# A change to a kernel

A Trainium2 kernel in raw Bass. Each change is traced through the code before it is run; then its result is given, and at the end why.

## The inputs

From the reference program:

~~~python
kernel_name = 'mk_prb_d1_jaxref_1024_081cb2'
def setup_inputs(seed: int = 0):
    np.random.seed(seed)
    _w = jnp.asarray
    def _L0_attn_setup():
        import jax, jax.numpy as jnp
        import numpy as np
        import math
        B, T, C = (2, 2048, 1024)
        H = 16
        D = C // H
        def alibi_slopes(n_heads):
            start = 2.0 ** (-2.0 ** (-(math.log2(n_heads) - 3)))
            return jnp.asarray([start * start ** i for i in range(n_heads)], dtype=jnp.float32)
        key = jax.random.key(seed)
        ks = jax.random.split(key, 6)
        x = jax.random.normal(ks[0], (B, T, C), dtype=jnp.float32)
        W_attn = jax.random.normal(ks[1], (C, 3 * C), dtype=jnp.float32) * 0.02
        b_attn = jnp.zeros((3 * C,), dtype=jnp.float32)
        W_proj = jax.random.normal(ks[2], (C, C), dtype=jnp.float32) * 0.02
        b_proj = jnp.zeros((C,), dtype=jnp.float32)
        temperature = jnp.ones((1,), dtype=jnp.float32) * 2.0
        return {'x': x, 'W_attn': W_attn, 'b_attn': b_attn, 'W_proj': W_proj, 'b_proj': b_proj, 'temperature': temperature}
    _L0_attn_in = _L0_attn_setup()
    def _L0_ffn_setup():
        import jax, jax.numpy as jnp
        import numpy as np
        DIM = 1024
        HIDDEN = 3072
        SCALE = 1.0 / 127.0
        def _dequant(w_int, dtype):
            return w_int.astype(dtype) * jnp.asarray(SCALE, dtype)
        key = jax.random.key(seed)
        k_x, k_g, k_u, k_d = jax.random.split(key, 4)
        x = jax.random.normal(k_x, (4, 2048, DIM), dtype=jnp.float32)
        w_gate = jax.random.randint(k_g, (HIDDEN, DIM), -127, 128, dtype=jnp.int32)
        w_up = jax.random.randint(k_u, (HIDDEN, DIM), -127, 128, dtype=jnp.int32)
        w_down = jax.random.randint(k_d, (DIM, HIDDEN), -127, 128, dtype=jnp.int32)
        return {'x': x, 'w_gate': w_gate, 'w_up': w_up, 'w_down': w_down}
    _L0_ffn_in = _L0_ffn_setup()
    _d = {
        "L0_attn_x": _L0_attn_in["x"],
        "L0_attn_W_attn": _L0_attn_in["W_attn"],
        "L0_attn_b_attn": _L0_attn_in["b_attn"],
        "L0_attn_W_proj": _L0_attn_in["W_proj"],
        "L0_attn_b_proj": _L0_attn_in["b_proj"],
        "L0_attn_temperature": _L0_attn_in["temperature"],
        "L0_ffn_w_gate": _L0_ffn_in["w_gate"],
        "L0_ffn_w_up": _L0_ffn_in["w_up"],
        "L0_ffn_w_down": _L0_ffn_in["w_down"],
    }
    _x0 = _d["L0_attn_x"]
    _d["L0_attn_x"] = jax.random.normal(jax.random.fold_in(jax.random.key(seed), 1), (8, 2048, 1024), dtype=_x0.dtype)
    del _x0
    return _d
~~~

## The kernel

This version passes the check below. Parts that the changes do not touch are left out, as marked.

~~~python
import contextlib
import math
import numpy as np
import ml_dtypes
import concourse.bass as bass
import concourse.mybir as mybir
from concourse.bass_utils import run_bass_kernel_spmd
from concourse.alu_op_type import AluOpType
F32 = mybir.dt.float32
BF16 = mybir.dt.bfloat16
I32 = mybir.dt.int32
AF = mybir.ActivationFunctionType
AX = mybir.AxisListType
BF = ml_dtypes.bfloat16
C = 1024
H = 16
HID = 3072
DC = C // 128
HCN = HID // 128
HCP = HCN // 2
NHP = H // 2
VW = 65
VS = 16 * 2 * VW
NU = 8 * NHP
LAG = 3
NF_ATT = 88
SEMS = (
    "l_id", "l_const", "l_x0", "l_x1", "l_x2", "l_x3", "l_wv0", "l_wv1", "l_wv2", "l_wv3", "l_wq", "l_st",
    "l_bp", "l_lw0", "l_lw1", "l_lw2", "s_h0", "s_h1", "s_h2", "s_h3",
    "l_ta0", "l_ta1", "l_ta2", "l_tb0", "l_tb1", "l_tb2", "l_yt0", "l_yt1",
    "l_hb0", "l_hb1", "l_hc", "l_xr0", "l_xr1", "s_out0", "s_out1",
    "g_set", "g_th", "g_s", "g_gu", "g_wq", "g_wd", "g_lw", "g_xr",
    "v_t", "v_cbq", "v_ln", "v_xn", "v_mx", "v_rc", "v_y", "v_h", "v_out",
    "a_sd", "a_xe", "a_cv", "a_cq", "a_v", "a_k", "a_e", "a_th", "a_g", "a_yb", "a_lw", "a_t",
    "p_xT", "p_v", "p_qk", "p_s", "p_av", "p_g", "p_u", "p_d", "p_dl",
)
NT = 16
NTB = 4
NF = NTB * HCN
def unit_of(n):
    p, x = divmod(n, 8)
    return p, x, x if p % 2 == 0 else 7 - x
def y_block(p, tt):
    j = tt if tt < 8 else 15 - tt
    x = j if p % 2 == 0 else 7 - j
    return 2 * x + (1 if tt < 8 else 0)
def batch_of(k):
    n, b = divmod(k, 3)
    j = unit_of(n)[2]
    if b == 0:
        return n, 15 - j, 0, 1024
    if b == 1:
        return n, 15 - j, 1024, (8 - j) * 128
    return n, j, 0, (j + 1) * 128
NSB = 3 * NU
NST = 3 * (NU + LAG)
def rows_at(k):
    n, b = divmod(k, 3)
    n -= LAG
    if n < 0 or n >= NU:
        return []
    return [[(n, 0)], [(n, 1), (n, 2), (n, 3)], []][b]
def qk_at(k):
    n, b = divmod(k, 3)
    p, x, _ = unit_of(n)
    return (p + 1, x) if b == 0 and n < NU - 8 else None
def gate_up_plan():
    room = []
    for k in range(NST):
        if k < NSB:
            t = 2 * (295 + 1.06 * batch_of(k)[3])
        else:
            t = 1500.0
        for n, r in rows_at(k):
            j = unit_of(n)[2]
            t -= 30 * ((16 - j) if r < 2 else (j + 1))
        if qk_at(k) is not None:
            t -= 8 * 216
        room.append(t)
    total = NF_ATT * 16 * 216
    lo, hi = -10000.0, 10000.0
    for _ in range(60):
        mid = (lo + hi) / 2
        if sum(max(0.0, x + mid) for x in room) < total:
            lo = mid
        else:
            hi = mid
    done, out = 0.0, []
    for x in room:
        done += max(0.0, x + hi)
        out.append(min(NF_ATT * 16, int(done / 216 + 0.5)))
    out[-1] = NF_ATT * 16
    return out
FM = gate_up_plan()
GU = [("g", 0)]
for _f in range(1, NF):
    GU += [("g", _f), ("u", _f - 1)]
GU.append(("u", NF - 1))
def gu_of(f):
    if f < NF_ATT:
        return f // 4, f % 4
    f -= NF_ATT
    return HCN - 2 + f % 4 // 2, f // 4 * 2 + f % 2
def v_at(i):
    if i == 1:
        return [(0, 0), (1, 0)]
    at = [(i - 1, 0)] if 3 <= i <= NT else []
    if 11 <= i <= NT:
        at += [(2 * (i - 11), 1), (2 * (i - 11) + 1, 1)]
    if i == NT + 1:
        at += [(tt, 1) for tt in range(12, NT)]
    return at
def qk0_at(i):
    return i // 4 - 1 if i % 4 == 1 and 5 <= i else None
def products():
    out = []
    for i in range(NT + 2):
        for tt, half in v_at(i):
# ... lines 119 to 128 left out
MADE = products()
PLACE = {what: s for s, what in enumerate(MADE)}
V_ORDER = {what: n for n, what in enumerate(w for w in MADE if w[0] == "v")}
def ended(k, what):
    m0 = FM[k - 1] if k else 0
    return [GU[m // 8][1] for m in range(m0, FM[k]) if m % 8 == 7 and GU[m // 8][0] == what]
def ended_late(what):
    return [GU[m // 8][1] for m in range(NF_ATT * 16, NF * 16) if m % 8 == 7 and GU[m // 8][0] == what]
def extra_loads():
    out = {}
    for p in range(2, NHP):
        f = FM[24 * (p - 2)] // 16 + 1 if p > 2 else 6
        f = f + (2 - f) % 4
        out[f] = ("q", p)
    f = FM[24 * 7] // 16 + 1
    f = f + (2 - f) % 4
    for c in range(3):
        out[f + 4 * c] = ("d", c)
    return out
EXTRA = extra_loads()
def staged_loads():
    out = [("g", 0), ("g", 1), ("q", 1), ("g", 2)]
    for f in range(NF):
        if f % 4 == 0 and f // 4 >= 1:
            if f + 2 in EXTRA:
                out.append(EXTRA[f + 2])
            elif f // 4 + 2 < HCN:
                out.append(("g", f // 4 + 2))
        if f in EXTRA and f // 4 + 2 < HCN:
            out.append(("g", f // 4 + 2))
    return out
STAGED = staged_loads()
def staged_to(what):
    return sum(32 if kind == "g" else 16 for kind, _ in STAGED[:STAGED.index(what) + 1])
NEARLY = sum(1 for what in EXTRA.values() if what[0] == "d")
NLATE = HCP - NEARLY + 4
def build_program(T):
    nc = bass.Bass("TRN2", target_bir_lowering=False)
    def din(name, shape, dt):
        return nc.dram_tensor(name, shape, dt, kind="ExternalInput").ap()
    xin = din("xin", [T, C], F32)
    wqk_r = din("wqk_r", [NHP, 128, 2048], F32)
    wv_r = din("wv_r", [8, 128, 1024], F32)
    battn_qk = din("battn_qk", [128, 16], F32)
# ... lines 173 to 175 left out
    temp = din("temp", [1, 1], F32)
    wg_r = din("wg_r", [HCN, 128, 1024], I32)
    wu_r = din("wu_r", [HCN, 128, 1024], I32)
    wd_r = din("wd_r", [HCP, 128, 2048], I32)
    ident = din("ident", [128, 128], BF16)
    invs = din("invs", [128, NHP], F32)
    out_d = nc.dram_tensor("out", [T, C], F32, kind="ExternalOutput").ap()
    h_sc = nc.dram_tensor("h_sc", [NTB, 128, HCN * 512], BF16, kind="Internal").ap()
    st = contextlib.ExitStack()
    with st:
        E = st.enter_context
        sem = {s: E(nc.semaphore(s)) for s in SEMS}
        def sb(stack, name, shape, dt):
            return stack.enter_context(nc.sbuf_tensor(name, shape, dt))
        ident_s = sb(st, "ident_s", [128, 128], BF16)
        bqk_s = sb(st, "bqk_s", [128, 16], F32)
        bv_s = sb(st, "bv_s", [128, DC], F32)
        bv127_s = sb(st, "bv127_s", [128, DC], F32)
        temp_s = sb(st, "temp_s", [128, 1], F32)
        t8_s = sb(st, "t8_s", [128, 1], F32)
        cvec_s = sb(st, "cvec_s", [128, 1], F32)
        eps_s = sb(st, "eps_s", [128, 1], F32)
        junk_s = sb(st, "junk_s", [128, 2], F32)
        invs_s = sb(st, "invs_s", [128, NHP], F32)
        cv8_s = sb(st, "cv8_s", [128, NHP], F32)
        cbq_s = sb(st, "cbq_s", [128, NHP], F32)
# ... lines 202 to 204 left out
            hb1 = sb(late, "hb1", [128, HCN * 512], BF16)
# ... lines 206 to 216 left out
        VY = sb(st, "VY", [128, (NHP + 1) * VS], BF16)
# ... lines 218 to 231 left out
        kst[1] = sb(st, "kst1", [128, T], BF16)
        with contextlib.ExitStack() as first:
            xstage = [sb(first, f"xstage{i}", [128, C], F32) for i in range(4)]
            wv_f = [sb(first, f"wv_f{i}", [128, 1024], F32) for i in range(4)]
            wv_b = sb(first, "wv_b", [128, DC * C], BF16)
            xn_st = [sb(first, f"xn_st{i}", [128, C], BF16) for i in range(4)]
            st6 = [sb(first, f"st6_{i}", [128, 12], F32) for i in range(4)]
            mv = [sb(first, f"mv{i}", [128, 2], F32) for i in range(4)]
            sd = [sb(first, f"sd{i}", [128, 1], F32) for i in range(4)]
            rs = [sb(first, f"rs{i}", [128, 1], F32) for i in range(4)]
        sc = sb(st, "sc", [128, 2 * 17 * 128], F32)
        with contextlib.ExitStack() as late:
            late_i = [sb(late, f"late_i{i}", [128, 2048], I32) for i in range(3)]
        with contextlib.ExitStack() as late:
            late_f = [sb(late, f"late_f{i}", [128, 2048], F32) for i in range(3)]
        pr = [sb(st, f"pr{i}", [128, 34 * 128], BF16) for i in range(3)]
        with contextlib.ExitStack() as late:
            hb0 = sb(late, "hb0", [128, HCN * 512], BF16)
        pt = [sb(st, f"pt{i}", [128, 34 * 128], BF16) for i in range(3)]
        with contextlib.ExitStack() as s4:
            ps_s = s4.enter_context(nc.psum_tensor("ps_s", [128, 2048], F32))
            ps_y = s4.enter_context(nc.psum_tensor("ps_y", [128, 512], F32))
            ps_r = s4.enter_context(nc.psum_tensor("ps_r", [128, 1536], F32))
        with contextlib.ExitStack() as s5:
            ps_dn = s5.enter_context(nc.psum_tensor("ps_dn", [128, 4096], F32))
        block = E(nc.Block())
        slope = _slopes()
        hb = [hb0, hb1]
        xT3 = xnT.rearrange("p (d t) -> p d t", d=DC)
        VY5 = VY.rearrange("p (s t j d) -> p s t j d", s=NHP + 1, t=NT, j=2)
        def ring(*what):
            b = PLACE[what] % 3
            return ps_r[:, b * 512:(b + 1) * 512]
        def row(n, r):
            p, _, j = unit_of(n)
            long, short = 16 - j, j + 1
            return ((15 - j, 2 * p, 0, long), (15 - j, 2 * p + 1, 17, long),
                    (j, 2 * p, long, short), (j, 2 * p + 1, 17 + long, short))[r]
        def scores(n, r, c0, w):
            long = 16 - unit_of(n)[2]
            o = r % 2 * 17 * 128 + (long * 128 if r >= 2 else 0) + c0
            return sc[:, o:o + w]
        @block.sync
        def _(e):
            def load_x(i):
                if i >= 4:
                    e.wait_ge(sem["v_xn"], i - 3)
                e.dma_start(out=xstage[i % 4][:, :], in_=xin[i * 128:(i + 1) * 128, :]).then_inc(
                    sem[f"l_x{i % 4}"], 16)
            def load_wv(c):
                if c >= 4:
                    e.wait_ge(sem["a_cv"], c - 3)
                e.dma_start(out=wv_f[c % 4][:, :], in_=wv_r[c, :, :]).then_inc(sem[f"l_wv{c % 4}"], 16)
            def turn(n, g):
                e.dma_start_transpose(
                    out=pt[n % 3][:, g * 17 * 128:(g + 1) * 17 * 128].rearrange("p (k q) -> p k q", q=128),
                    in_=pr[n % 3][:, g * 17 * 128:(g + 1) * 17 * 128]).then_inc(
                        sem[f"l_t{'ab'[g]}{n % 3}"], 16)
            def store_h(f):
                hc, tb = gu_of(f)
                e.wait_ge(sem["v_h"], f + 1)
                e.dma_start(out=h_sc[tb, :, hc * 512:(hc + 1) * 512], in_=hst[f % 4][:, :]).then_inc(
                    sem[f"s_h{tb}"], 16)
            def load_staged(o):
# ... lines 296 to 304 left out
                if kind == "g":
                    e.dma_start(out=stage_i[:, 0:1024], in_=wg_r[c, :, :]).then_inc(sem["l_st"], 16)
                    e.dma_start(out=stage_i[:, 1024:2048], in_=wu_r[c, :, :]).then_inc(sem["l_st"], 16)
                elif kind == "q":
                    e.dma_start(out=stage_f[:, :], in_=wqk_r[c, :, :]).then_inc(sem["l_st"], 16)
                else:
                    e.dma_start(out=stage_i[:, :], in_=wd_r[c, :, :]).then_inc(sem["l_st"], 16)
            def load_late(t):
                if t >= 3:
                    e.wait_ge(sem["g_lw" if (t - 3) % 2 == 0 else "a_lw"], (t - 3) // 2 + 1)
                if t < HCP - NEARLY:
                    e.dma_start(out=late_i[t % 3][:, :], in_=wd_r[t + NEARLY, :, :]).then_inc(
                        sem[f"l_lw{t % 3}"], 16)
                else:
                    e.dma_start(out=late_f[t % 3][:, :], in_=wproj_r[t - HCP + NEARLY, :, :]).then_inc(
                        sem[f"l_lw{t % 3}"], 16)
            for i in range(2):
# ... lines 322 to 339 left out
            def store_and_load(f):
                store_h(f)
                h, x = divmod(f, 4)
                if x == 0 and f + 2 in EXTRA:
                    load_staged(STAGED.index(EXTRA[f + 2]))
                if (x == 0 and h and f + 2 not in EXTRA or f in EXTRA) and h + 2 < HCN:
                    load_staged(STAGED.index(("g", h + 2)))
            for k in range(NST):
                if k < NSB and k % 3 == 2:
                    n = k // 3
                    if n >= 3:
                        e.wait_ge(sem["p_av"], n - 2)
                    for g in range(2):
                        e.wait_ge(sem["a_e"], 4 * n + g + 3)
                        turn(n, g)
                for f in ended(k, "u"):
                    store_and_load(f)
                n = k // 3 - LAG
                if k % 3 == 1 and n >= 0 and n % 8 == 7:
                    p = n // 8
                    e.wait_ge(sem["v_y"], n + 1)
                    e.dma_start_transpose(out=VY[:, p * VS:p * VS + T].rearrange("p (k q) -> p k q", q=128),
                                          in_=ysb[p % 2][:, :]).then_inc(sem[f"l_yt{p % 2}"], 16)
                if k == NSB + 2:
                    e.wait_ge(sem["v_mx"], 2 * NSB)
                    e.wait_ge(sem["a_e"], 4 * NU)
                    for n in range(NU - 3, NU):
                        for x in "ab":
                            e.wait_ge(sem[f"l_t{x}{n % 3}"], 16 * (n // 3 + 1))
                    for t in range(3):
                        load_late(t)
            e.wait_ge(sem["p_av"], NU)
            e.wait_ge(sem["s_h0"], 16 * (HCN - 2))
            e.dma_start(out=hb0[:, 0:(HCN - 2) * 512], in_=h_sc[0, :, 0:(HCN - 2) * 512]).then_inc(
                sem["l_hc"], 16)
            t = 3
            for f in ended_late("u"):
                store_h(f)
                if f == NF_ATT + 3:
                    e.wait_ge(sem["s_h0"], 16 * HCN)
                    e.dma_start(out=hb0[:, (HCN - 2) * 512:], in_=h_sc[0, :, (HCN - 2) * 512:]).then_inc(
                        sem["l_hb0"], 16)
                if f > NF_ATT and t < HCP - NEARLY:
                    load_late(t)
                    t += 1
            e.wait_ge(sem["s_h2"], 16 * HCN)
            e.wait_ge(sem["s_h3"], 16 * HCN)
            while t < NLATE:
                load_late(t)
                if t == HCP - NEARLY:
                    e.dma_start(out=bias_b[:, :], in_=bproj[:, :].broadcast_to([128, C])).then_inc(
                        sem["l_bp"], 16)
                    e.wait_ge(sem["p_u"], NF)
                    e.wait_ge(sem["s_h1"], 16 * HCN)
                    e.dma_start(out=hb1[:, :], in_=h_sc[1, :, :]).then_inc(sem["l_hb1"], 16)
                t += 1
            for tb in range(2, NTB):
                e.wait_ge(sem[f"s_h{tb}"], 16 * HCN)
                e.wait_ge(sem["p_d"], 4 * (tb - 1))
                e.dma_start(out=hb[tb % 2][:, :], in_=h_sc[tb, :, :]).then_inc(sem[f"l_hb{tb % 2}"], 16)
        @block.gpsimd
        def _(e):
            def convert_gu(h):
                e.wait_ge(sem["l_st"], staged_to(("g", h)))
                if h >= 2:
                    e.wait_ge(sem["p_u"], 4 * (h - 1))
                e.tensor_copy(wgbuf[h % 2][:, :], stage_i[:, 0:1024]).then_inc(sem["g_gu"], 1)
                e.tensor_copy(wubuf[h % 2][:, :], stage_i[:, 1024:2048]).then_inc(sem["g_gu"], 1)
            def convert_wq(p):
                e.wait_ge(sem["l_st"], staged_to(("q", p)))
                if p >= 2:
                    e.wait_ge(sem["p_qk"], 8 * (p - 1))
                e.tensor_copy(wqk_b[p % 2][:, :], stage_f[:, :]).then_inc(sem["g_wq"], 1)
            def convert_wd(c):
                e.wait_ge(sem["l_st"], staged_to(("d", c)))
                e.wait_ge(sem["p_qk"], 8 * NHP)
                if c >= 2:
                    e.wait_ge(sem["p_s"], 2 * (NSB - 24))
                e.tensor_copy(wdres[:, c * 2048:(c + 1) * 2048], stage_i[:, :]).then_inc(sem["g_wd"], 1)
            def convert_late(t):
                e.wait_ge(sem[f"l_lw{t % 3}"], 16 * (t // 3 + 1))
                if t < HCP - NEARLY:
                    c = t + NEARLY
                    e.tensor_copy(wdres[:, c * 2048:(c + 1) * 2048], late_i[t % 3][:, :]).then_inc(
                        sem["g_lw"], 1)
                else:
                    c = t - HCP + NEARLY
                    e.tensor_copy(wpj_b[:, c * 2048:(c + 1) * 2048], late_f[t % 3][:, :]).then_inc(
                        sem["g_lw"], 1)
            def silu(f):
                e.wait_ge(sem["a_th"], f + 1)
                e.tensor_scalar(th_s[f % 2][:, :], th_s[f % 2][:, :], 1.0, 1.0, AluOpType.add,
                                AluOpType.mult).then_inc(sem["g_th"], 1)
                e.wait_ge(sem["g_th"], f + 1)
                e.wait_ge(sem["a_g"], f + 1)
                if f >= 2:
                    e.wait_ge(sem["v_h"], f - 1)
                e.tensor_tensor(gs_s[f % 2][:, :], th_s[f % 2][:, :], gh_s[f % 2][:, :],
                                AluOpType.mult).then_inc(sem["g_s"], 1)
            e.memset(VY.rearrange("p (s g d) -> p s g d", s=NHP + 1, d=VW)[:, 1:, :, 64:65], 1.0).then_inc(
                sem["g_set"], 1)
            e.iota(ramp[:, :], [[1, T]], base=-T, channel_multiplier=0,
# ... lines 442 to 450 left out
            def gate_and_loads(f):
                silu(f)
                h, x = divmod(f, 4)
                if x == 0 and 2 <= h + 1 < HCN:
                    convert_gu(h + 1)
                if f in EXTRA:
                    kind, c = EXTRA[f]
                    if kind == "q":
                        convert_wq(c)
                    else:
                        convert_wd(c)
            for k in range(NST):
                for f in ended(k, "g"):
                    gate_and_loads(f)
            t = 0
            for f in ended_late("g"):
                gate_and_loads(f)
                if f == NF_ATT + max(t, 1):
                    convert_late(t)
                    t += 2
            e.wait_ge(sem["v_h"], NF)
            while t < NLATE:
                convert_late(t)
                t += 2
            e.wait_ge(sem["g_gu"], 2 * HCN)
            e.wait_ge(sem["l_bp"], 16)
            for tt in range(NT):
                if tt >= 2:
                    e.wait_ge(sem["v_out"], 2 * (tt - 1))
                e.dma_start(out=xres[tt % 2][:, :], in_=xin[tt * 128:(tt + 1) * 128, :]).then_inc(
                    sem[f"l_xr{tt % 2}"], 16)
                if tt >= 1:
                    e.wait_ge(sem[f"l_xr{(tt - 1) % 2}"], 16 * ((tt - 1) // 2 + 1))
                    e.tensor_tensor(xres[(tt - 1) % 2][:, :], xres[(tt - 1) % 2][:, :], bias_b[:, :],
                                    AluOpType.add).then_inc(sem["g_xr"], 1)
            e.wait_ge(sem["l_xr1"], 16 * (NT // 2))
            e.tensor_tensor(xres[1][:, :], xres[1][:, :], bias_b[:, :], AluOpType.add).then_inc(sem["g_xr"], 1)
        @block.vector
        def _(e):
            e.memset(eps_s[:, :], 1e-5).then_inc(sem["v_t"], 1)
            def stats(i):
                b = i % 4
                e.wait_ge(sem[f"l_x{b}"], 16 * (i // 4 + 1))
                for k in range(2):
                    e.bn_stats(st6[b][:, 6 * k:6 * k + 6], xstage[b][:, k * 512:(k + 1) * 512]).then_inc(
                        sem["v_ln"], 1)
                e.wait_ge(sem["v_ln"], 4 * i + 2 - (1 if i > 2 else 0))
                e.bn_aggr(mv[b][:, :], st6[b][:, :]).then_inc(sem["v_ln"], 1)
            def normed(i):
                b = i % 4
                e.wait_ge(sem["a_sd"], i + 1)
                e.reciprocal(rs[b][:, :], sd[b][:, :]).then_inc(sem["v_ln"], 1)
                e.wait_ge(sem["v_ln"], 4 * i + 4 + (3 if 2 <= i < NT - 1 else 0))
                if i >= 4:
                    e.wait_ge(sem["p_xT"], i - 3)
                e.tensor_scalar(xn_st[b][:, :], xstage[b][:, :], mv[b][:, 0:1], rs[b][:, :],
                                AluOpType.subtract, AluOpType.mult).then_inc(sem["v_xn"], 1)
            for i in range(2):
                stats(i)
                normed(i)
            e.wait_ge(sem["l_const"], 16 * 4)
            e.tensor_scalar(t8_s[:, :], temp_s[:, :], 8.0, None, AluOpType.mult).then_inc(sem["v_t"], 1)
            e.wait_ge(sem["v_t"], 2)
            e.reciprocal(cvec_s[:, :], t8_s[:, :]).then_inc(sem["v_t"], 1)
            e.wait_ge(sem["v_t"], 3)
            e.tensor_scalar(cv8_s[:, :], invs_s[:, :], cvec_s[:, :], None, AluOpType.mult).then_inc(
                sem["v_cbq"], 1)
            e.wait_ge(sem["v_cbq"], 1)
            e.tensor_tensor(cbq_s[:, :], bqk_s[:, 0:NHP], cv8_s[:, :], AluOpType.mult).then_inc(
                sem["v_cbq"], 1)
            e.tensor_scalar(bv127_s[:, :], bv_s[:, :], 127.0, None, AluOpType.mult).then_inc(
                sem["v_cbq"], 1)
            for i in range(2, NT + 1):
                if i < NT:
                    stats(i)
                if i > 2:
                    normed(i - 1)
            def biased(k):
                n, i, c0, w = batch_of(k)
                p, _, j = unit_of(n)
                b = k % 3
                wide = (i + 1) * 128
                for g in range(2):
                    e.wait_ge(sem["p_s"], 2 * k + g + 1)
                    if k == 0:
                        e.wait_ge(sem["g_set"], 3)
                        e.wait_ge(sem["p_v"], 2 * NT)
                    if n and b < 2:
                        e.wait_ge(sem["a_e"], 4 * (n - 1) + 2 * b + g + 1)
                    at = n % 2 * 6 + 2 * b + g
                    start = 3.0e38
                    if b == 1:
                        e.wait_ge(sem["v_mx"], 2 * (k - 1) + g + 1)
                        start = cm[:, at - 2:at - 1]
                    e.tensor_tensor_reduce(scores(n, g + (2 if b == 2 else 0), c0, w),
                                           ps_s[:, g * 1024:g * 1024 + w],
                                           ramp[:, T - wide + c0:T - wide + c0 + w], -slope[2 * p + g], start,
                                           AluOpType.add, AluOpType.min, cm[:, at:at + 1]).then_inc(
                                               sem["v_mx"], 1)
            def normalised(n):
                p, x, _ = unit_of(n)
                par = n % 2
                y3 = ps_y[:, 0:4 * VW].rearrange("p (i d) -> p i d", d=VW)
                e.wait_ge(sem["p_av"], n + 1)
                e.reciprocal(rc[:, par * 4:par * 4 + 4].unsqueeze(2), y3[:, :, 64:65]).then_inc(sem["v_rc"], 1)
                e.wait_ge(sem["v_rc"], n + 1)
                if p >= 2 and x == 0:
                    e.wait_ge(sem[f"l_yt{p % 2}"], 16 * (p // 2))
                e.scalar_tensor_tensor(
                    ysb[p % 2][:, x * 256:(x + 1) * 256].rearrange("p (i d) -> p i d", d=64),
                    y3[:, :, 0:64], 127.0,
                    rc[:, par * 4:par * 4 + 4].unsqueeze(2).broadcast_to([128, 4, 64]),
                    AluOpType.mult, AluOpType.mult).then_inc(sem["v_y"], 1)
            def gate_times_up(f):
                e.wait_ge(sem["g_s"], f + 1)
                e.wait_ge(sem["p_u"], f + 1)
                if f >= NF_ATT + 4:
                    e.wait_ge(sem[f"s_h{gu_of(f - 4)[1]}"], 16 * HCN)
                elif f >= 4:
                    e.wait_ge(sem[f"s_h{f % 4}"], 16 * (f // 4))
                e.scalar_tensor_tensor(hst[f % 4][:, :], ring("u", f), 1.0 / 127.0, gs_s[f % 2][:, :],
                                       AluOpType.mult, AluOpType.mult).then_inc(sem["v_h"], 1)
            for k in range(NST):
                if k < NSB:
                    biased(k)
                if k % 3 == 1 and k // 3 >= LAG:
                    normalised(k // 3 - LAG)
                for f in ended(k, "u"):
                    gate_times_up(f)
            for f in ended_late("u"):
                gate_times_up(f)
            for tt in range(NT):
# ... lines 583 to 585 left out
                for half in range(2):
# ... lines 587 to 591 left out
                    e.scalar_tensor_tensor(outsb[tt % 2][:, half * 512:(half + 1) * 512],
                                           ps_dn[:, bk * 512:(bk + 1) * 512], 1.0 / 127.0,
                                           xres[tt % 2][:, half * 512:(half + 1) * 512],
                                           AluOpType.mult, AluOpType.add).then_inc(sem["v_out"], 1)
        @block.scalar
        def _(e):
            def evac_qk(p, u):
                tc = u // 2
                e.wait_ge(sem["p_qk"], 8 * p + u + 1)
                if p == 0 and u == 0:
                    e.wait_ge(sem["v_cbq"], 3)
                if u % 2:
                    e.activation(kst[p % 2][:, tc * 512:(tc + 1) * 512], ring("q", p, u), AF.Identity,
                                 bias=bqk_s[:, 8 + p:9 + p]).then_inc(sem["a_k"], 1)
                else:
                    e.activation(qst[p % 2][:, tc * 512:(tc + 1) * 512], ring("q", p, u), AF.Identity,
                                 bias=cbq_s[:, p:p + 1], scale=cv8_s[:, p:p + 1]).then_inc(sem["a_k"], 1)
            def tanh_gate(f):
                e.wait_ge(sem["p_g"], f + 1)
                if f >= 2:
                    e.wait_ge(sem["g_s"], f - 1)
                e.activation(th_s[f % 2][:, :], ring("g", f), AF.Tanh, scale=0.5 / 127.0).then_inc(
                    sem["a_th"], 1)
                e.activation(gh_s[f % 2][:, :], ring("g", f), AF.Copy, scale=0.5 / 127.0).then_inc(
                    sem["a_g"], 1)
            def convert_wv(c):
                e.wait_ge(sem[f"l_wv{c % 4}"], 16 * (c // 4 + 1))
                e.activation(wv_b[:, c * 1024:(c + 1) * 1024], wv_f[c % 4][:, :], AF.Copy).then_inc(
                    sem["a_cv"], 1)
            def convert_late(t):
                e.wait_ge(sem[f"l_lw{t % 3}"], 16 * (t // 3 + 1))
                if t < HCP - NEARLY:
                    c = t + NEARLY
                    e.activation(wdres[:, c * 2048:(c + 1) * 2048], late_i[t % 3][:, :], AF.Copy).then_inc(
                        sem["a_lw"], 1)
                else:
                    c = t - HCP + NEARLY
                    e.activation(wpj_b[:, c * 2048:(c + 1) * 2048], late_f[t % 3][:, :], AF.Copy).then_inc(
                        sem["a_lw"], 1)
            def deviation(i):
                b = i % 4
                e.wait_ge(sem["v_ln"], 4 * i + 3 - (1 if i > 2 else 0))
                e.activation(sd[b][:, :], mv[b][:, 1:2], AF.Sqrt, bias=eps_s[:, :]).then_inc(sem["a_sd"], 1)
            def turned_x(i):
                e.wait_ge(sem["p_xT"], i + 1)
                e.activation(xT3[:, :, i * 128:(i + 1) * 128],
                             ps_s[:, i % 2 * 1024:i % 2 * 1024 + 1024].rearrange("p (d t) -> p d t", d=DC),
                             AF.Copy).then_inc(sem["a_xe"], 1)
            e.dma_start(out=ident_s[:, :], in_=ident[:, :]).then_inc(sem["l_id"], 16)
            for dst, src in ((temp_s[:, :], temp[:, :].broadcast_to([128, 1])),
                             (bqk_s[:, :], battn_qk[:, :]), (invs_s[:, :], invs[:, :]),
                             (bv_s[:, :], battn_v[:, :])):
                e.dma_start(out=dst, in_=src).then_inc(sem["l_const"], 16)
            e.wait_ge(sem["v_t"], 1)
            e.activation(junk_s[:, 0:1], eps_s[:, :], AF.Sqrt).then_inc(sem["a_t"], 1)
            deviation(0)
# ... lines 648 to 677 left out
            def weights(n, r):
                _, _, b0, blocks = row(n, r)
                at = n % 2 * 6 + 2 + r
                e.wait_ge(sem["v_mx"], 6 * n + r + 3)
                if r == 0 and n >= 3:
                    for x in "ab":
                        e.wait_ge(sem[f"l_t{x}{n % 3}"], 16 * (n // 3))
                e.activation(pr[n % 3][:, b0 * 128:(b0 + blocks) * 128], scores(n, r, 0, blocks * 128), AF.Exp,
                             bias=cm[:, at:at + 1], scale=-1.0).then_inc(sem["a_e"], 1)
            def value_bias(p):
                e.wait_ge(sem[f"l_yt{p % 2}"], 16 * (p // 2 + 1))
                e.activation(VY[:, p * VS:p * VS + T], VY[:, p * VS:p * VS + T], AF.Identity,
                             bias=bv127_s[:, p:p + 1]).then_inc(sem["a_yb"], 1)
            for k in range(NST):
                if k < NSB and qk_at(k) is not None:
                    evac_qk(*qk_at(k))
                for f in ended(k, "g"):
                    tanh_gate(f)
                if k < NSB and k % 3:
                    for r in range(2):
                        weights(k // 3, r + (0 if k % 3 == 1 else 2))
                n = k // 3 - LAG - 2
                if k % 3 == 0 and n >= 0 and n % 8 == 7:
                    value_bias(n // 8)
            t = 1
            for f in ended_late("g"):
                tanh_gate(f)
                if f == NF_ATT + t:
                    convert_late(t)
                    t += 2
            value_bias(NHP - 1)
            e.wait_ge(sem["v_h"], NF)
            while t < NLATE:
                convert_late(t)
                t += 2
            for tt in range(NT):
                if tt < NT - 1:
                    e.wait_ge(sem["v_out"], 2 * tt + 2)
                    e.dma_start(out=out_d[tt * 128:(tt + 1) * 128, :], in_=outsb[tt % 2][:, :]).then_inc(
                        sem[f"s_out{tt % 2}"], 16)
                    continue
# ... lines 719 to 726 left out
        def _(e):
            def bank_free(*what):
# ... lines 729 to 738 left out
                if kind == "u":
                    e.wait_ge(sem["v_h"], of[0] + 1)
            def q_or_k(p, u):
                f0 = (u % 2) * 128
                tc = u // 2
                bank_free("q", p, u)
                ps = ring("q", p, u)
                for dc in range(DC):
                    mm = e.matmul(ps, wqk_b[p % 2][:, f0 + dc * 256:f0 + dc * 256 + 128],
                                  xnT[:, dc * T + tc * 512:dc * T + (tc + 1) * 512],
                                  start=(dc == 0), stop=(dc == DC - 1))
                mm.then_inc(sem["p_qk"], 1)
            def gate_up(m0, m1):
                for m in range(m0, m1):
# ... lines 753 to 755 left out
                    if dc == 0:
                        bank_free(what, f)
                        if what == "g":
                            e.wait_ge(sem["g_gu"], 2 * hc + 2)
                    w = wubuf[hc % 2] if what == "u" else wgbuf[hc % 2]
                    mm = e.matmul(ring(what, f), w[:, dc * 128:(dc + 1) * 128],
# ... lines 762 to 765 left out
            def turn_x(i):
                e.wait_ge(sem["v_xn"], i + 1)
                if i >= 2:
                    e.wait_ge(sem["a_xe"], i - 1)
                for dc in range(DC):
                    mm = e.matmul(ps_s[:, i % 2 * 1024 + dc * 128:i % 2 * 1024 + dc * 128 + 128],
                                  xn_st[i % 4][:, dc * 128:(dc + 1) * 128], ident_s[:, :],
                                  start=(dc % 4 == 0), stop=(dc % 4 == 3))
                mm.then_inc(sem["p_xT"], 1)
            def value(tt, half):
                e.wait_ge(sem["a_xe"], tt + 1)
                bank_free("v", tt, half)
                ps = ring("v", tt, half)
                for dc in range(DC):
                    if tt == 0 and dc % 2 == 0:
                        e.wait_ge(sem["a_cv"], half * 4 + dc // 2 + 1)
                    mm = e.matmul(ps, xnT[:, dc * T + tt * 128:dc * T + (tt + 1) * 128],
                                  wv_b[:, half * 4096 + dc * 512:half * 4096 + dc * 512 + 512],
                                  start=(dc == 0), stop=(dc == DC - 1))
                mm.then_inc(sem["p_v"], 1)
# ... lines 786 to 813 left out
            def weighted(n, r):
# ... lines 815 to 817 left out
                if r == 0 and n:
                    e.wait_ge(sem["v_y"], n)
                if r == 0 and n == 0:
                    e.wait_ge(sem["a_v"], 2 * NT)
# ... lines 822 to 825 left out
                if r == 3:
                    mm.then_inc(sem["p_av"], 1)
            for k in range(NST):
                m0 = FM[k - 1] if k else 0
# ... lines 830 to 841 left out
            gate_up(NF_ATT * 16, NF * 16)
            def down(tt, hc, half):
                tb, ts = divmod(tt, 4)
                r0 = tt % 4 * 1024 + half * 512
                return e.matmul(ps_dn[:, r0:r0 + 512], hb[tb % 2][:, hc * 512 + ts * 128:hc * 512 + ts * 128 + 128],
                                wdres[:, hc * 1024 + half * 512:hc * 1024 + half * 512 + 512],
                                start=(hc == 0), stop=False)
            def project(tt, p, half):
                r0 = tt % 4 * 1024 + half * 512
                b = y_block(p, tt)
                return e.matmul(ps_dn[:, r0:r0 + 512], VY[:, p * VS + b * 128:p * VS + b * 128 + 128],
                                wpj_b[:, p * C + half * 512:p * C + half * 512 + 512],
                                start=False, stop=(p == NHP - 1))
            e.wait_ge(sem["v_y"], NU)
            e.wait_ge(sem["v_mx"], 2 * NSB)
            e.wait_ge(sem["l_hc"], 16)
            e.wait_ge(sem["v_h"], NF)
            for hc in range(HCN):
                if hc % 2 == 0:
                    c = hc // 2
                    if c < NEARLY:
                        e.wait_ge(sem["g_wd"], c + 1)
                    elif (c - NEARLY) % 2 == 0:
                        e.wait_ge(sem["g_lw"], (c - NEARLY) // 2 + 1)
                    else:
                        e.wait_ge(sem["a_lw"], (c - NEARLY) // 2 + 1)
                if hc == HCN - 2:
                    e.wait_ge(sem["l_hb0"], 16)
                for tt in range(4):
                    for half in range(2):
                        down(tt, hc, half)
            for tt in range(NT):
                tb, ts = divmod(tt, 4)
                if tt == 0:
                    e.wait_ge(sem["a_yb"], NHP)
                    e.wait_ge(sem["g_lw"], (NLATE + 1) // 2)
                    e.wait_ge(sem["a_lw"], NLATE // 2)
                if tt >= 4:
                    e.wait_ge(sem["v_out"], 2 * (tt - 3))
                    if ts == 0:
                        e.wait_ge(sem[f"l_hb{tb % 2}"], 16 * (tb // 2 + 1))
                if tt == NT - 1:
                    for half in range(2):
                        for hc in range(HCN):
                            down(tt, hc, half)
                        for p in range(NHP):
                            mm = project(tt, p, half)
                        mm.then_inc(sem["p_d" if half else "p_dl"], 1)
# ... lines 890 to 900 left out
def _slopes():
    start = 2.0 ** (-(2.0 ** -(math.log2(H) - 3)))
    return [float(np.float32(start * start ** i)) for i in range(H)]
def _consts():
    inv = np.repeat(1.0 / np.array(_slopes(), dtype=np.float64).reshape(NHP, 2), 64, axis=1)
    return {
        "ident": np.eye(128, dtype=BF),
        "invs": np.ascontiguousarray(inv.T.astype(np.float32)),
    }
# ... lines 910 to 934 left out
def kernel(L0_attn_x, L0_attn_W_attn, L0_attn_b_attn, L0_attn_W_proj,
           L0_attn_b_proj, L0_attn_temperature, L0_ffn_w_gate, L0_ffn_w_up,
           L0_ffn_w_down):
    T = int(L0_attn_x.shape[1])
# ... lines 939 to 953 left out
~~~

## The check

Each version is built for the chip and then run in the instruction-level simulator with its race detector on. The run must end, and the outputs must be finite and agree with the reference within bounds. A version can fail by a data race, a semaphore race, a deadlock, NaN or inf, wrong values, a read of memory that it has not written, or a refusal by the build. The simulator fills memory that was never written with NaN and refuses most reads of bytes that still belong to an earlier tile.

## Change 1, to the kernel above

~~~diff
--- before.py
+++ after.py
@@ -23,7 +23,7 @@
 VS = 16 * 2 * VW
 NU = 8 * NHP
 LAG = 3
-NF_ATT = 88
+NF_ATT = 92
 SEMS = (
     "l_id", "l_const", "l_x0", "l_x1", "l_x2", "l_x3", "l_wv0", "l_wv1", "l_wv2", "l_wv3", "l_wq", "l_st",
     "l_bp", "l_lw0", "l_lw1", "l_lw2", "s_h0", "s_h1", "s_h2", "s_h3",
@@ -70,7 +70,7 @@
         if k < NSB:
             t = 2 * (295 + 1.06 * batch_of(k)[3])
         else:
-            t = 1500.0
+            t = 3000.0
         for n, r in rows_at(k):
             j = unit_of(n)[2]
             t -= 30 * ((16 - j) if r < 2 else (j + 1))
@@ -97,9 +97,9 @@
     GU += [("g", _f), ("u", _f - 1)]
 GU.append(("u", NF - 1))
 def gu_of(f):
-    if f < NF_ATT:
+    if f < NF - 8:
         return f // 4, f % 4
-    f -= NF_ATT
+    f -= NF - 8
     return HCN - 2 + f % 4 // 2, f // 4 * 2 + f % 2
 def v_at(i):
     if i == 1:
@@ -162,6 +162,9 @@
     return sum(32 if kind == "g" else 16 for kind, _ in STAGED[:STAGED.index(what) + 1])
 NEARLY = sum(1 for what in EXTRA.values() if what[0] == "d")
 NLATE = HCP - NEARLY + 4
+LATE_ON = ["a", "a", "a"] + ["ga"[t % 2] for t in range(NLATE - 3)]
+def late_done(t):
+    return f"{LATE_ON[t]}_lw", LATE_ON[:t + 1].count(LATE_ON[t])
 def build_program(T):
     nc = bass.Bass("TRN2", target_bir_lowering=False)
     def din(name, shape, dt):
@@ -241,12 +244,14 @@
             rs = [sb(first, f"rs{i}", [128, 1], F32) for i in range(4)]
         sc = sb(st, "sc", [128, 2 * 17 * 128], F32)
         with contextlib.ExitStack() as late:
-            late_i = [sb(late, f"late_i{i}", [128, 2048], I32) for i in range(3)]
-        with contextlib.ExitStack() as late:
-            late_f = [sb(late, f"late_f{i}", [128, 2048], F32) for i in range(3)]
+            hb0 = sb(late, "hb0", [128, HCN * 512], BF16)
         pr = [sb(st, f"pr{i}", [128, 34 * 128], BF16) for i in range(3)]
         with contextlib.ExitStack() as late:
-            hb0 = sb(late, "hb0", [128, HCN * 512], BF16)
+            last_i = sb(late, "last_i", [128, 2176], I32)
+            late_i = [sb(late, f"late_i{i}", [128, 2048], I32) for i in range(2)] + [last_i[:, 0:2048]]
+        with contextlib.ExitStack() as late:
+            last_f = sb(late, "last_f", [128, 2176], F32)
+            late_f = [sb(late, f"late_f{i}", [128, 2048], F32) for i in range(2)] + [last_f[:, 0:2048]]
         pt = [sb(st, f"pt{i}", [128, 34 * 128], BF16) for i in range(3)]
         with contextlib.ExitStack() as s4:
             ps_s = s4.enter_context(nc.psum_tensor("ps_s", [128, 2048], F32))
@@ -311,7 +316,8 @@
                     e.dma_start(out=stage_i[:, :], in_=wd_r[c, :, :]).then_inc(sem["l_st"], 16)
             def load_late(t):
                 if t >= 3:
-                    e.wait_ge(sem["g_lw" if (t - 3) % 2 == 0 else "a_lw"], (t - 3) // 2 + 1)
+                    name, count = late_done(t - 3)
+                    e.wait_ge(sem[name], count)
                 if t < HCP - NEARLY:
                     e.dma_start(out=late_i[t % 3][:, :], in_=wd_r[t + NEARLY, :, :]).then_inc(
                         sem[f"l_lw{t % 3}"], 16)
@@ -360,26 +366,26 @@
                     e.wait_ge(sem["v_y"], n + 1)
                     e.dma_start_transpose(out=VY[:, p * VS:p * VS + T].rearrange("p (k q) -> p k q", q=128),
                                           in_=ysb[p % 2][:, :]).then_inc(sem[f"l_yt{p % 2}"], 16)
-                if k == NSB + 2:
+                if k == NSB + 1:
                     e.wait_ge(sem["v_mx"], 2 * NSB)
                     e.wait_ge(sem["a_e"], 4 * NU)
                     for n in range(NU - 3, NU):
                         for x in "ab":
                             e.wait_ge(sem[f"l_t{x}{n % 3}"], 16 * (n // 3 + 1))
-                    for t in range(3):
-                        load_late(t)
-            e.wait_ge(sem["p_av"], NU)
-            e.wait_ge(sem["s_h0"], 16 * (HCN - 2))
-            e.dma_start(out=hb0[:, 0:(HCN - 2) * 512], in_=h_sc[0, :, 0:(HCN - 2) * 512]).then_inc(
-                sem["l_hc"], 16)
+                    e.wait_ge(sem["s_h0"], 16 * sum(1 for i in range(k + 1) for f in ended(i, "u") if gu_of(f)[1] == 0))
+                    e.dma_start(out=hb0[:, 0:(HCN - 3) * 512], in_=h_sc[0, :, 0:(HCN - 3) * 512]).then_inc(
+                        sem["l_hc"], 16)
+                if k >= NSB and k % 3 == 2:
+                    e.wait_ge(sem["p_av"], k // 3 - LAG + 1)
+                    load_late(k // 3 - NU)
             t = 3
             for f in ended_late("u"):
                 store_h(f)
-                if f == NF_ATT + 3:
+                if f == NF - 5:
                     e.wait_ge(sem["s_h0"], 16 * HCN)
-                    e.dma_start(out=hb0[:, (HCN - 2) * 512:], in_=h_sc[0, :, (HCN - 2) * 512:]).then_inc(
+                    e.dma_start(out=hb0[:, (HCN - 3) * 512:], in_=h_sc[0, :, (HCN - 3) * 512:]).then_inc(
                         sem["l_hb0"], 16)
-                if f > NF_ATT and t < HCP - NEARLY:
+                if f >= NF - 3:
                     load_late(t)
                     t += 1
             e.wait_ge(sem["s_h2"], 16 * HCN)
@@ -389,10 +395,10 @@
                 if t == HCP - NEARLY:
                     e.dma_start(out=bias_b[:, :], in_=bproj[:, :].broadcast_to([128, C])).then_inc(
                         sem["l_bp"], 16)
-                    e.wait_ge(sem["p_u"], NF)
-                    e.wait_ge(sem["s_h1"], 16 * HCN)
-                    e.dma_start(out=hb1[:, :], in_=h_sc[1, :, :]).then_inc(sem["l_hb1"], 16)
                 t += 1
+            e.wait_ge(sem["p_u"], NF)
+            e.wait_ge(sem["s_h1"], 16 * HCN)
+            e.dma_start(out=hb1[:, :], in_=h_sc[1, :, :]).then_inc(sem["l_hb1"], 16)
             for tb in range(2, NTB):
                 e.wait_ge(sem[f"s_h{tb}"], 16 * HCN)
                 e.wait_ge(sem["p_d"], 4 * (tb - 1))
@@ -462,16 +468,12 @@
             for k in range(NST):
                 for f in ended(k, "g"):
                     gate_and_loads(f)
-            t = 0
             for f in ended_late("g"):
                 gate_and_loads(f)
-                if f == NF_ATT + max(t, 1):
+            e.wait_ge(sem["v_h"], NF)
+            for t in range(NLATE):
+                if LATE_ON[t] == "g":
                     convert_late(t)
-                    t += 2
-            e.wait_ge(sem["v_h"], NF)
-            while t < NLATE:
-                convert_late(t)
-                t += 2
             e.wait_ge(sem["g_gu"], 2 * HCN)
             e.wait_ge(sem["l_bp"], 16)
             for tt in range(NT):
@@ -494,37 +496,38 @@
                 for k in range(2):
                     e.bn_stats(st6[b][:, 6 * k:6 * k + 6], xstage[b][:, k * 512:(k + 1) * 512]).then_inc(
                         sem["v_ln"], 1)
-                e.wait_ge(sem["v_ln"], 4 * i + 2 - (1 if i > 2 else 0))
+                e.wait_ge(sem["v_ln"], 4 * i + 2 - (1 if i > 4 else 0))
                 e.bn_aggr(mv[b][:, :], st6[b][:, :]).then_inc(sem["v_ln"], 1)
             def normed(i):
                 b = i % 4
                 e.wait_ge(sem["a_sd"], i + 1)
                 e.reciprocal(rs[b][:, :], sd[b][:, :]).then_inc(sem["v_ln"], 1)
-                e.wait_ge(sem["v_ln"], 4 * i + 4 + (3 if 2 <= i < NT - 1 else 0))
+                e.wait_ge(sem["v_ln"], 4 * i + 4 + (3 if 4 <= i < NT - 1 else 0))
                 if i >= 4:
                     e.wait_ge(sem["p_xT"], i - 3)
                 e.tensor_scalar(xn_st[b][:, :], xstage[b][:, :], mv[b][:, 0:1], rs[b][:, :],
                                 AluOpType.subtract, AluOpType.mult).then_inc(sem["v_xn"], 1)
-            for i in range(2):
+            for i in range(4):
                 stats(i)
                 normed(i)
-            e.wait_ge(sem["l_const"], 16 * 4)
-            e.tensor_scalar(t8_s[:, :], temp_s[:, :], 8.0, None, AluOpType.mult).then_inc(sem["v_t"], 1)
-            e.wait_ge(sem["v_t"], 2)
-            e.reciprocal(cvec_s[:, :], t8_s[:, :]).then_inc(sem["v_t"], 1)
-            e.wait_ge(sem["v_t"], 3)
-            e.tensor_scalar(cv8_s[:, :], invs_s[:, :], cvec_s[:, :], None, AluOpType.mult).then_inc(
-                sem["v_cbq"], 1)
-            e.wait_ge(sem["v_cbq"], 1)
-            e.tensor_tensor(cbq_s[:, :], bqk_s[:, 0:NHP], cv8_s[:, :], AluOpType.mult).then_inc(
-                sem["v_cbq"], 1)
-            e.tensor_scalar(bv127_s[:, :], bv_s[:, :], 127.0, None, AluOpType.mult).then_inc(
-                sem["v_cbq"], 1)
-            for i in range(2, NT + 1):
+            for i in range(4, NT + 1):
                 if i < NT:
                     stats(i)
-                if i > 2:
+                if i > 4:
                     normed(i - 1)
+                if i == 5:
+                    e.wait_ge(sem["l_const"], 16 * 4)
+                    e.tensor_scalar(t8_s[:, :], temp_s[:, :], 8.0, None, AluOpType.mult).then_inc(sem["v_t"], 1)
+                    e.wait_ge(sem["v_t"], 2)
+                    e.reciprocal(cvec_s[:, :], t8_s[:, :]).then_inc(sem["v_t"], 1)
+                    e.wait_ge(sem["v_t"], 3)
+                    e.tensor_scalar(cv8_s[:, :], invs_s[:, :], cvec_s[:, :], None, AluOpType.mult).then_inc(
+                        sem["v_cbq"], 1)
+                    e.wait_ge(sem["v_cbq"], 1)
+                    e.tensor_tensor(cbq_s[:, :], bqk_s[:, 0:NHP], cv8_s[:, :], AluOpType.mult).then_inc(
+                        sem["v_cbq"], 1)
+                    e.tensor_scalar(bv127_s[:, :], bv_s[:, :], 127.0, None, AluOpType.mult).then_inc(
+                        sem["v_cbq"], 1)
             def biased(k):
                 n, i, c0, w = batch_of(k)
                 p, _, j = unit_of(n)
@@ -564,7 +567,7 @@
             def gate_times_up(f):
                 e.wait_ge(sem["g_s"], f + 1)
                 e.wait_ge(sem["p_u"], f + 1)
-                if f >= NF_ATT + 4:
+                if f >= NF - 4:
                     e.wait_ge(sem[f"s_h{gu_of(f - 4)[1]}"], 16 * HCN)
                 elif f >= 4:
                     e.wait_ge(sem[f"s_h{f % 4}"], 16 * (f // 4))
@@ -630,7 +633,7 @@
                         sem["a_lw"], 1)
             def deviation(i):
                 b = i % 4
-                e.wait_ge(sem["v_ln"], 4 * i + 3 - (1 if i > 2 else 0))
+                e.wait_ge(sem["v_ln"], 4 * i + 3 - (1 if i > 4 else 0))
                 e.activation(sd[b][:, :], mv[b][:, 1:2], AF.Sqrt, bias=eps_s[:, :]).then_inc(sem["a_sd"], 1)
             def turned_x(i):
                 e.wait_ge(sem["p_xT"], i + 1)
@@ -696,20 +699,18 @@
                 if k < NSB and k % 3:
                     for r in range(2):
                         weights(k // 3, r + (0 if k % 3 == 1 else 2))
-                n = k // 3 - LAG - 2
-                if k % 3 == 0 and n >= 0 and n % 8 == 7:
+                n = k // 3 - LAG - 4
+                if k < NSB and k % 3 == 0 and n >= 0 and n % 8 == 7:
                     value_bias(n // 8)
-            t = 1
             for f in ended_late("g"):
                 tanh_gate(f)
-                if f == NF_ATT + t:
-                    convert_late(t)
-                    t += 2
+                if f >= NF - 3:
+                    convert_late(f - NF + 3)
             value_bias(NHP - 1)
             e.wait_ge(sem["v_h"], NF)
-            while t < NLATE:
-                convert_late(t)
-                t += 2
+            for t in range(3, NLATE):
+                if LATE_ON[t] == "a":
+                    convert_late(t)
             for tt in range(NT):
                 if tt < NT - 1:
                     e.wait_ge(sem["v_out"], 2 * tt + 2)
@@ -852,30 +853,32 @@
                 return e.matmul(ps_dn[:, r0:r0 + 512], VY[:, p * VS + b * 128:p * VS + b * 128 + 128],
                                 wpj_b[:, p * C + half * 512:p * C + half * 512 + 512],
                                 start=False, stop=(p == NHP - 1))
-            e.wait_ge(sem["v_y"], NU)
             e.wait_ge(sem["v_mx"], 2 * NSB)
             e.wait_ge(sem["l_hc"], 16)
-            e.wait_ge(sem["v_h"], NF)
             for hc in range(HCN):
                 if hc % 2 == 0:
                     c = hc // 2
                     if c < NEARLY:
                         e.wait_ge(sem["g_wd"], c + 1)
-                    elif (c - NEARLY) % 2 == 0:
-                        e.wait_ge(sem["g_lw"], (c - NEARLY) // 2 + 1)
                     else:
-                        e.wait_ge(sem["a_lw"], (c - NEARLY) // 2 + 1)
-                if hc == HCN - 2:
+                        name, count = late_done(c - NEARLY)
+                        e.wait_ge(sem[name], count)
+                if hc == HCN - 3:
                     e.wait_ge(sem["l_hb0"], 16)
                 for tt in range(4):
                     for half in range(2):
+                        if hc == 0 and tt == 2:
+                            if half == 0:
+                                e.wait_ge(sem["v_y"], NU)
+                            else:
+                                e.wait_ge(sem["v_h"], NF)
                         down(tt, hc, half)
             for tt in range(NT):
                 tb, ts = divmod(tt, 4)
                 if tt == 0:
                     e.wait_ge(sem["a_yb"], NHP)
-                    e.wait_ge(sem["g_lw"], (NLATE + 1) // 2)
-                    e.wait_ge(sem["a_lw"], NLATE // 2)
+                    e.wait_ge(sem["g_lw"], LATE_ON.count("g"))
+                    e.wait_ge(sem["a_lw"], LATE_ON.count("a"))
                 if tt >= 4:
                     e.wait_ge(sem["v_out"], 2 * (tt - 3))
                     if ts == 0:
~~~

### Trace

1. The diff in order.
 - `NF_ATT` 88 to 92 and tail room 3000: alter `FM` and `ended`.
 - `gu_of`: split pinned at `NF - 8` = 88.
 - `LATE_ON`, `late_done`: new engine split of late conversions (`g_lw`, `a_lw`).
 - SBUF: `hb0` moves over `pr`, the late stages over `pt`.
 - Sync: slot wait in `load_late`; first `hb0` load at k = 193; late loads at k = 194, 197, 200; the second `hb0` load starts at hc 21; `hb1` load moves later.
 - GpSimd and ScalarE: late conversion order; `value_bias` two units later.
 - VectorE: LayerNorm prologue of four tiles, constants at i = 5, `v_ln` counts, the `NF - 4` test.
 - PE: `v_y` and `v_h` waits move inside the first down products.

2. Plan. Rooms for k < 192 sum to about 64*6383 - 61*1020 - 56*1728 = 249500; the tail gives 9*3000 - 3*1020 = 23940. The target is 1472*216 = 317952, so each k gains about 221; the smallest rooms stay positive. k = 194..200 take about (18960 + 1547)/216 = 95 matmuls, hence FM[193] is about 1377. FM[168] is about 1141, so the `d` loads fall at f = 74, 78, 82: NEARLY = 3, NLATE = 13. The `q` loads, about 159 matmuls apart, do not collide.

3. `gu_of` and h buffers. f = 88..91 give (22,0), (22,1), (23,0), (23,1); 92..95 give (22,2), (22,3), (23,2), (23,3). Does `gate_times_up` still protect `hst[f % 4]`? f = 88 waits `s_h0` 352, the 22nd tb-0 store, f = 84. f = 89, 90, 91 wait likewise on f = 85, 86, 87. f = 92 takes the `NF - 4` branch and waits `s_h0` 384, covering 88 and 90. f = 95 waits `s_h1` 384, covering 91. All are earlier stores on sync, so no cycle. `convert_gu(23)` runs at g88 and waits `p_u` 88; u87 comes before g90 in `GU`, which first needs hc 23. Buffer 0 keeps hc 22 for f = 92, 93.

4. First `hb0` load. It reads hc 0..20 of tb 0, the last being f = 80. u80 is GU index 162 and ends at m = 1303, below 1377; tracing shows u84 also ended. The wait counts exactly the tb-0 stores that sync issued through k = 193, and no later one can be in flight, so partial increments cannot stand in. The second load, at f = 91, waits `s_h0` 384 and brings hc 21..23. PE waits `l_hb0` at `HCN - 3` = 21, matching. `ended_late("u")` is 91..95 (index 184 is u91), so `f == NF - 5` is reached.

5. Addresses. `hb0` is 24576 B and starts at `pr`, whose total is 26112 B. Are all `pr` readers finished? k = 193 waits `a_e` 256 and both transpose semaphores for units 61, 62, 63, whose counts cover earlier use of the slots. The transposes of unit 63 were issued at k = 191. Closed.
 `last_i` is 2176*4 = 8704 B, exactly `pt[0]`. `late_i[0]` occupies 8704..16896, inside `pt[1]`; `late_i[1]` occupies 16896..25088, the tail of `pt[1]` and part of `pt[2]`. The total stays under `pt`'s 26112. Slots of units 61, 62, 63 are 1, 2, 0. k = 194 waits `p_av` 62, so load 0 follows unit 61; k = 197 waits 63 for load 1; k = 200 waits 64 for load 2. Each matches its overlay. `late_f` has the same layout.

6. Late conversions. LATE_ON = a a a g a g a g a g a g a: eight a, five g. ScalarE does 0, 1, 2 at `ended_late("g")` = 93, 94, 95, then 4, 6, 8, 10, 12; GpSimd does 3, 5, 7, 9, 11. Each order is increasing, so `late_done` counts are right. Load 3 waits `a_lw` 1, load 5 `a_lw` 3, load 6 `g_lw` 1, load 9 `a_lw` 5 (t = 6), load 12 `g_lw` 4 (t = 9): always the same slot's previous reader. PE's c = 3..11 use t = 0..8, and its final waits are 5 and 8.
 Cycle? Sync at f = 93 waits conversion 0, which needs load 0 (k = 194) and tanh 93; neither needs load 3. Conversions 3 and above follow `v_h` NF, which needs stores sync issues before f = 95. No cycle. The early writes to `wdres` follow p_g 94, after the attention loop on PE, and follow the `v_mx` wait through `l_lw`.

7. Moved `hb1` load. It still waits `p_u` NF and `s_h1` 384; only later loads, none dependent on `hb1`, precede it. `bias_b` still follows full `s_h2` and `s_h3`.

8. VectorE counts. Tiles 0..3 use four increments each, ending at 16. stats(4): two make 18, wait 18, then 19. i = 5: 21, wait 21, then 22; normed(4) reciprocal makes 23, wait 16 + 4 + 3 = 23. i = 15: 61, 62, normed(14) 63, wait 63. normed(15): 64, wait 64. `deviation(4)` waits 19, `deviation(5)` 22: both just past their `bn_aggr`. Reuse of `sd[0]` by deviation(4) follows reciprocal 0; of `mv[0]`, `a_sd` was waited on by normed(0). The Trainium skill says the pipeline drain does not make a same-engine read after write safe; these semaphores supply the order.

9. Constants after normed(4). Could `evac_qk(0, 0)`, waiting `v_cbq` 3, block deviation(4)? `qk0_at` first yields tc 0 at i = 5, where `v_at` also gives tile 4, which needs deviation(4). The ScalarE loop body is left out, so this placement is inferred only in part. Inputs come through `l_const`, started earlier on ScalarE. `bv127_s` is read far later.

10. PE prologue of the down phase. Banks 0..3 are `ps_s`, bank 4 `ps_y`, banks 5..7 `ps_r`. hc = 0, tt = 0, 1 write banks 0..3 after `v_mx` 384. tt = 2 half 0 writes bank 4 after `v_y` 64; half 1 writes bank 5 after `v_h` 96, which through `g_s` also covers ScalarE's ring reads. The Trainium skill makes any two engines in one bank and quadrant a collision; here concurrent users sit in different banks. `hb0` is guarded by `l_hc`, `wdres` by `g_wd`.

11. `value_bias`: n = k//3 - 7 with k < 192 reaches n = 7, ..., 55, hence p = 0..6, and the last call does 7: `a_yb` 8. Nothing before the projection waits for it.

12. Weighing. No fault was found. The riskiest new access is the first `hb0` load over `pr`, closed by the `a_e`, `l_ta`/`l_tb` and `s_h0` waits at k = 193. The residual risk is the unprinted ScalarE prologue and `bank_free`. The forecast is a pass.

Verdict before the run: it passes the check (chance of passing: 87 in 100).

### Result

The version passed the check. It also gave the right result on a Trainium2 chip.

## Why change 1 passed

A near version failed with a data race:

~~~text
RaceCondition: Single-core race (core 0)
READ(pt0) without proper synchronization with prior op WRITE(late_i0) that updates l_lw0 to 16, but this READ only waited on l_lw0 >= 0. The prior op is SDMA packets on HWDGE queue of SP (qSPDynamicHW) engines 0,1,2,3,4,5,6,7,8,9,10,11,12,13,14,15 (#305 on engine 0).
Prior Instruction I-693 :  SP DMACopy out=[dt.int32@late_i0_set:[[2048, 128], [1, 2048]]] in=[dt.int32@wd_r_set+786432:[[2048, 128], [1, 2048]]] queue=qSPDynamicHW mode=Copy oob_is_err=True cce_op=AluOpType.bypass single_packet=False ant_dge_precooked=True  update:S[l_lw0]+=16
[cut]
~~~

From that version to this one:

~~~diff
--- before.py
+++ after.py
@@ -248,7 +248,9 @@
         pr = [sb(st, f"pr{i}", [128, 34 * 128], BF16) for i in range(3)]
         with contextlib.ExitStack() as late:
-            late_i = [sb(late, f"late_i{i}", [128, 2048], I32) for i in range(3)]
+            last_i = sb(late, "last_i", [128, 2176], I32)
+            late_i = [sb(late, f"late_i{i}", [128, 2048], I32) for i in range(2)] + [last_i[:, 0:2048]]
         with contextlib.ExitStack() as late:
-            late_f = [sb(late, f"late_f{i}", [128, 2048], F32) for i in range(3)]
+            last_f = sb(late, "last_f", [128, 2176], F32)
+            late_f = [sb(late, f"late_f{i}", [128, 2048], F32) for i in range(2)] + [last_f[:, 0:2048]]
         pt = [sb(st, f"pt{i}", [128, 34 * 128], BF16) for i in range(3)]
         with contextlib.ExitStack() as s4:
~~~

The place most likely to break was loading the late weights into bytes that `pt` still holds while the last attention units run. At k = 194, 197 and 200, sync waits `p_av` 62, 63 and 64, so loads 0, 1 and 2 follow units 61, 62 and 63. Those units use `pt[n % 3]`: slots 1, 2 and 0.

`last_i = sb(late, "last_i", [128, 2176], I32)` comes first and fills 2176*4 = 8704 bytes, exactly `pt[0]`. That puts `late_i[0]` at 8704..16896, inside `pt[1]`, and `late_i[1]` at 16896..25088, over the end of `pt[1]` and part of `pt[2]`. Load 2, into `last_i`, waits for unit 63. So each load waits for the unit that last read its bytes.

The near version allocated three 8192-byte buffers in order. `late_i0` then lay over `pt0`, and load 0 waited only for unit 61 while unit 63 still had to read `pt[0]`. The message names that pair: `READ(pt0)` against `WRITE(late_i0)`. The reader is likely a `weighted` matmul of unit 63; the message does not show its instruction.

The rule, from the code and message: an overlaid load must be ordered after PE's last read of those bytes, here by the `p_av` waits.

The trace in hindsight. Step 5 decided it: it laid out `last_i`, `late_i[0]` and `late_i[1]` in bytes over `pt`, named slots 1, 2, 0 and matched each load to `p_av` 62, 63, 64, which is what the near version got wrong. Step 12 called the `hb0` load over `pr` the riskiest access, though the near version failed on the `pt` overlay that step 5 had closed. Step 9 rested partly on the left-out ScalarE loop and step 12 on unprinted `bank_free`; the pass settles those doubts for this run in the simulator, and the chip result was right too.

To carry over. When a change overlays staging buffers on rotating slots and staggers their loads by unit, write each buffer's byte range against the slots and check that each load waits for the last unit to read every slot it touches.
